# A change to a kernel

A Trainium2 kernel in Tile for eight cores. Each change is traced through the code before it is run; then its result is given, and at the end why.

## The inputs

From the reference program:

~~~python
kernel_name = 'mk_flamingo_gated_d1_seqx_r4_635fb9'
~~~

The reference program's inputs, by name, type and shape, before any split over the cores:

~~~text
x: bfloat16 [32, 128, 512]
ctx_512: bfloat16 [32, 128, 128]
g_xattn: bfloat16 [1]
g_ffn: bfloat16 [1]
L0_xattn_Wq: bfloat16 [2048, 512]
L0_xattn_w_kc_q: bfloat16 [16, 128, 384]
L0_xattn_w_kc_kv: bfloat16 [16, 128, 128]
L0_xattn_W_qr: bfloat16 [16, 384, 64]
L0_xattn_W_kr: bfloat16 [16, 128, 64]
L0_xattn_Wo: bfloat16 [512, 2048]
L0_ffn_router: bfloat16 [512, 8]
L0_ffn_w_up_gate: bfloat16 [8, 512, 704]
L0_ffn_w_down: bfloat16 [8, 352, 512]
L0_ffn_shared_w_up_gate: bfloat16 [512, 2816]
L0_ffn_shared_w_down: bfloat16 [1408, 512]
~~~

## The kernel

This version passes the check below.

~~~python
import numpy as np
import ml_dtypes
import concourse.bass as bass
from concourse import mybir
from concourse.kernels.custom_comms.mesh import tile_mesh_allgather_device
from concourse.libnrt import PhysicalAddress, get_dma_mask_from_physical, logical_to_physical_core_id
F32 = mybir.dt.float32
F16 = mybir.dt.float16
BF16 = mybir.dt.bfloat16
I32 = mybir.dt.int32
U32 = mybir.dt.uint32
ACT = mybir.ActivationFunctionType
ALU = mybir.AluOpType
AX = mybir.AxisListType
GROUPS = [list(range(8))]
NSTAT = 8
NOVF = 7
NBLK = NSTAT + NOVF
CAP = 1280.0
EPS = 1e-5
def input_shard_spec():
    all8 = ("core_a", "core_b", "hbm")
    return {
        "x": (all8, None, None),
        "ctx_512": (all8, None, None),
        "L0_xattn_Wq": (all8, None),
        "L0_xattn_w_kc_q": (all8, None, None),
        "L0_xattn_W_qr": (all8, None, None),
        "L0_xattn_w_kc_kv": (all8, None, None),
        "L0_xattn_Wo": (None, all8),
    }
def _tables():
    inv = 1.0 / 10000.0 ** (np.arange(0, 128, 2, dtype=np.float32) / 128)
    fr = np.arange(128, dtype=np.float32)[:, None] * inv[None]
    sin = np.repeat(np.sin(fr), 2, -1).astype(np.float32)
    cos = np.repeat(np.cos(fr), 2, -1).astype(np.float32)
    sinr = np.concatenate([-sin[:, :64], sin[:, 64:]], -1)
    ident = np.eye(128, dtype=np.float32)
    upper = (np.arange(128)[:, None] < np.arange(128)[None]).astype(np.float32)
    iota8 = np.tile(np.arange(8, dtype=np.float32)[None], (128, 1))
    iota16 = np.tile(np.arange(16, dtype=np.float32)[None], (128, 1))
    stat = np.tile(128.0 * np.arange(8, dtype=np.float32)[None], (128, 1))
    f32 = np.concatenate([cos, sinr, iota8, iota16, stat], 1).astype(np.float32)
    ones = np.ones((128, 128), np.float32)
    f16 = np.concatenate([ident, upper, ones], 1).astype(np.float16)
    mask = np.zeros((8, 16, 8, 8), np.float32)
    for r in range(8):
        mask[r, :, :r, :] = 1.0
    return f32, f16, ident.astype(ml_dtypes.bfloat16), mask.reshape(8, -1)
def _root_route(arm):
    rank = arm.logical % 8
    root = logical_to_physical_core_id(arm.logical - rank, arm.node_id_4, trn_type="TRN2")
    pa = PhysicalAddress.from_phys(root, node_id=arm.node_id_4)
    legal = get_dma_mask_from_physical(arm.pa.phys, root)
    picked = [e for e in range(16) if legal >> e & 1][:8]
    assert len(picked) == 8
    return rank, {"pid": pa.pnc, "routing_id": pa.rid, "dma_engine_mask": sum(1 << e for e in picked)}
def kernel(tc, ins, outs):
    nc = tc.nc
    out = outs[0]
    f32np, f16np, idbf_np, mask_np = _tables()
    c32_d = nc.inline_tensor(f32np, name="c32tab")
    c16_d = nc.inline_tensor(f16np, name="c16tab")
    idb_d = nc.inline_tensor(idbf_np, name="idbtab")
    msk_d = nc.inline_tensor(mask_np, name="msktab")
    def act_copy(o, i):
        return nc.scalar.activation(o, i, ACT.Copy)
    def dve_copy(o, i):
        return nc.vector.tensor_copy(o, i)
    def after(later, earlier):
        tc.add_manual_dep(later.ins, earlier.ins.name, mybir.DependencyInfo(mybir.DependencyClass.Sync, mybir.DependencyReason.DATA), reason="bulk load behind the exchanges")
    with (
        tc.tile_pool(name="per", bufs=1) as per,
        tc.tile_pool(name="wst", bufs=5) as wst,
        tc.tile_pool(name="dr", bufs=1, space=bass.MemoryType.DRAM) as dr,
        tc.psum_pool(name="ps", bufs=1) as psp,
    ):
        nbuf = {"sc": 4, "cx": 2, "tp": 1, "po": 1}
        def ps(shape, dt=F32, tag="sc"):
            return psp.tile(shape, dt, name=f"ps_{tag}", tag=tag, bufs=nbuf[tag])
        pre_cm = tc.tile_pool(name="att", bufs=1)
        att = pre_cm.__enter__()
        at2_cm = tc.tile_pool(name="at2", bufs=2)
        at2 = at2_cm.__enter__()
        pre_cm2 = tc.tile_pool(name="pre", bufs=1)
        pre = pre_cm2.__enter__()
        wkq = pre.tile([128, 2, 384], BF16, name="wkq")
        nc.sync.dma_start(out=wkq[:], in_=ins["L0_xattn_w_kc_q"].rearrange("h k q -> k h q"))
        idb = per.tile([128, 128], BF16, name="idb")
        nc.scalar.dma_start(out=idb[:], in_=idb_d[:, :])
        wqr = pre.tile([128, 2, 3, 64], BF16, name="wqr")
        nc.sync.dma_start(out=wqr[:], in_=ins["L0_xattn_W_qr"].rearrange("h (j q) r -> q h j r", q=128))
        wq = pre.tile([128, 2, 512], BF16, name="wq")
        nc.scalar.dma_start(out=wq[:], in_=ins["L0_xattn_Wq"].rearrange("(h k) d -> k h d", k=128))
        c32 = per.tile([128, 288], F32, name="c32")
        nc.scalar.dma_start(out=c32[:], in_=c32_d[:, :])
        cx = pre.tile([128, 4, 128], BF16, name="cx")
        nc.sync.dma_start(out=cx[:], in_=ins["ctx_512"].rearrange("t p d -> p t d"))
        c16 = per.tile([128, 384], F16, name="c16")
        nc.scalar.dma_start(out=c16[:], in_=c16_d[:, :])
        id16 = c16[:, 0:128]
        upper = c16[:, 128:256]
        ones = c16[:, 256:384]
        cosT = c32[:, 0:128]
        sinT = c32[:, 128:256]
        iota8 = c32[:, 256:264]
        iota16 = c32[:, 264:280]
        stat8 = c32[:, 280:288]
        xb = per.tile([128, 4, 512], BF16, name="xb")
        for t in range(0, 4, 2):
            nc.sync.dma_start(out=xb[:, t:t + 2], in_=ins["x"][t:t + 2].rearrange("t p d -> p t d"))
        wkr = pre.tile([128, 16, 64], BF16, name="wkr")
        nc.scalar.dma_start(out=wkr[:], in_=ins["L0_xattn_W_kr"].rearrange("h d r -> d h r"))
        gsc = per.tile([128, 2], BF16, name="gsc")
        nc.scalar.dma_start(out=gsc[:, 0:1], in_=ins["g_xattn"][:].partition_broadcast(128))
        nc.scalar.dma_start(out=gsc[:, 1:2], in_=ins["g_ffn"][:].partition_broadcast(128))
        wo = pre.tile([128, 4, 256], BF16, name="wo")
        wkv = pre.tile([128, 2, 128], BF16, name="wkv")
        rtr = per.tile([128, 4, 8], BF16, name="rtr")
        msk = per.tile([16, 64], F32, name="msk")
        pid = nc.sync.partition_id()
        mh = per.tile([128, 4], F32, name="mh")
        nc.gpsimd.memset(mh[:], -0.5)
        zt = per.tile([128, 512], F16, name="zt")
        nc.gpsimd.memset(zt[:], 0.0)
        one8 = per.tile([128, 8], F32, name="one8")
        nc.gpsimd.memset(one8[:], 1.0)
        xg = dr.tile([NBLK * 128, 512], F16, name="xg")
        og = dr.tile([NBLK * 128, 512], F16, name="og")
        x1 = per.tile([128, 4, 512], F32, name="x1")
        xn2 = per.tile([128, 4, 512], F16, name="xn2")
        xn2T = per.tile([128, 4, 512], F16, name="xn2T")
        wsu = per.tile([128, 4, 2816], BF16, name="wsu")
        wsd = per.tile([128, 11, 512], BF16, name="wsd")
        th = per.tile([128, 2], F32, name="th")
        def ln_stats(src, st, t):
            nc.vector.bn_stats(st[:, t, 0:6], src)
            nc.vector.bn_aggr(st[:, t, 6:8], st[:, t, 0:6])
        def rstd_of(st, t0, t1):
            nc.vector.tensor_scalar_add(st[:, t0:t1, 8:9], st[:, t0:t1, 7:8], EPS)
            nc.gpsimd.tensor_tensor(st[:, t0:t1, 9:10], st[:, t0:t1, 8:9], mh[:, t0:t1].unsqueeze(2), ALU.pow)
        order_cm = tc.manual_schedule(engines={mybir.EngineType.PE, mybir.EngineType.Activation, mybir.EngineType.DVE, mybir.EngineType.Pool})
        order_cm.__enter__()
        warm = per.tile([128, 8], F32, name="warm")
        nc.scalar.activation(warm[:], one8[:], ACT.Exp)
        kvr = att.tile([128, 4, 128], F16, name="kvr")
        ta = pre.tile([128, 4, 128], F32, name="ta")
        tb = pre.tile([128, 4, 128], F32, name="tb")
        nc.gpsimd.tensor_tensor(ta[:], cx[:], cosT.unsqueeze(1).to_broadcast([128, 4, 128]), ALU.mult)
        wkT = pre.tile([128, 6, 128], BF16, name="wkT")
        pt = ps([128, 6, 128], BF16)
        for h in range(2):
            for j in range(3):
                nc.tensor.transpose(pt[:, h * 3 + j, :], wkq[:, h, j * 128:(j + 1) * 128], idb[:])
        dve_copy(wkT[:], pt[:])
        pp = ps([128, 2, 64])
        for h in range(2):
            for j in range(3):
                nc.tensor.matmul(pp[:, h, :], wkT[:, h * 3 + j, :], wqr[:, h, j, :], start=(j == 0), stop=(j == 2))
        ph = pre.tile([128, 2, 64], F16, name="ph")
        dve_copy(ph[:], pp[:])
        pw = ps([128, 4, 2, 64])
        for c in range(4):
            for h in range(2):
                nc.tensor.matmul(pw[:, c, h, :], wq[:, h, c * 128:(c + 1) * 128], ph[:, h, :], start=True, stop=True)
        wf_m = pre.tile([128, 512], F16, name="wf_m")
        act_copy(wf_m[:], pw[:].rearrange("p c h r -> p (c h r)"))
        wf = pre.tile([128, 8, 512], F16, name="wf")
        tile_mesh_allgather_device(tc, wf[:], wf_m[:], "R p f -> S p R f", replica_groups=GROUPS)
        st1 = pre.tile([128, 4, 10], F32, name="st1")
        xn = pre.tile([128, 4, 512], F16, name="xn")
        xnT = pre.tile([128, 4, 512], F16, name="xnT")
        nc.vector.tensor_tensor(tb[:, :, 0:64], cx[:, :, 64:128], sinT[:, 0:64].unsqueeze(1).to_broadcast([128, 4, 64]), ALU.mult)
        nc.vector.tensor_tensor(tb[:, :, 64:128], cx[:, :, 0:64], sinT[:, 64:128].unsqueeze(1).to_broadcast([128, 4, 64]), ALU.mult)
        ln_stats(xb[:, 0, :], st1, 0)
        nc.vector.tensor_tensor(kvr[:], ta[:], tb[:], ALU.add)
        ln_stats(xb[:, 1, :], st1, 1)
        rstd_of(st1, 0, 2)
        kvT = pre.tile([128, 512], F16, name="kvT")
        pt = ps([128, 512], F16, "tp")
        for b in range(4):
            nc.tensor.transpose(pt[:, b * 128:(b + 1) * 128], kvr[:, b, :], id16)
        gate = dve_copy(kvT[:], pt[:])
        after(nc.sync.dma_start(out=wo[:], in_=ins["L0_xattn_Wo"].rearrange("(c p) k -> p c k", p=128)), gate)
        after(nc.sync.dma_start(out=wkv[:], in_=ins["L0_xattn_w_kc_kv"].rearrange("h k d -> k h d")), gate)
        krT = att.tile([128, 8, 512], F16, name="krT")
        qrT = att.tile([128, 8, 512], F16, name="qrT")
        ln_stats(xb[:, 2, :], st1, 2)
        ln_stats(xb[:, 3, :], st1, 3)
        rstd_of(st1, 2, 4)
        nc.scalar.activation(th[:], gsc[:], ACT.Tanh)
        for p in range(8):
            pk = ps([128, 512], F32, "cx" if p % 3 == 2 else "sc")
            nc.tensor.matmul(pk[:], wkr[:, 2 * p:2 * p + 2, :].rearrange("d h r -> d (h r)"), kvT[:], start=True, stop=True)
            act_copy(krT[:, p, :], pk[:])
        for t in range(4):
            nc.vector.tensor_scalar(xn[:, t, :], xb[:, t, :], st1[:, t, 6:7], st1[:, t, 9:10], ALU.subtract, ALU.mult)
        for cc in range(2):
            pt = ps([128, 2, 512], F16)
            for c2 in range(2):
                c = cc * 2 + c2
                for t in range(4):
                    nc.tensor.transpose(pt[:, c2, t * 128:(t + 1) * 128], xn[:, t, c * 128:(c + 1) * 128], id16)
            (dve_copy if cc == 0 else act_copy)(xnT[:, cc * 2:cc * 2 + 2, :], pt[:])
        woT = pre.tile([128, 2, 512], BF16, name="woT")
        pt = ps([128, 2, 512], BF16)
        for h in range(2):
            for c in range(4):
                nc.tensor.transpose(pt[:, h, c * 128:(c + 1) * 128], wo[:, c, h * 128:(h + 1) * 128], idb[:])
        act_copy(woT[:], pt[:])
        g_m = pre.tile([128, 1024], F16, name="g_m")
        gw = att.tile([128, 8, 1024], F16, name="gw")
        def fold_out():
            for h in range(2):
                pg = ps([128, 512])
                nc.tensor.matmul(pg[:], wkv[:, h, :], woT[:, h, :], start=True, stop=True)
                nc.scalar.activation(g_m[:, h * 512:(h + 1) * 512], pg[:], ACT.Copy, scale=th[:, 0:1])
            tile_mesh_allgather_device(tc, gw[:], g_m[:], "R p f -> S p R f", replica_groups=GROUPS, stream="g")
        def q_rope(p, copy):
            pq = ps([128, 512], F32, "cx")
            for c in range(4):
                nc.tensor.matmul(pq[:], wf[:, p, c * 128:(c + 1) * 128], xnT[:, c, :], start=(c == 0), stop=(c == 3))
            return copy(qrT[:, p, :], pq[:])
        st2 = per.tile([128, 4, 10], F32, name="st2")
        G = [dict() for _ in range(8)]
        B = [dict() for _ in range(4)]
        def scores(i):
            b, q4 = divmod(i, 2)
            sl = slice(b * 128, (b + 1) * 128)
            g = G[i]
            g["ex"] = at2.tile([128, 8, 128], F16, name="ex", bufs=3)
            for n in ("nmx", "sm", "rc"):
                g[n] = at2.tile([128, 8], F32, name=n, bufs=3)
            g["sc"] = [ps([128, 4, 128]), ps([128, 4, 128])]
            for p4 in range(4):
                p = q4 * 4 + p4
                for h2 in range(2):
                    nc.tensor.matmul(g["sc"][h2][:, p4, :], qrT[64 * h2:64 * h2 + 64, p, sl], krT[64 * h2:64 * h2 + 64, p, sl], start=True, stop=True)
        def maxes(i):
            g = G[i]
            for h2 in range(2):
                nc.vector.tensor_reduce(g["nmx"][:, h2 * 4:h2 * 4 + 4], g["sc"][h2][:], AX.X, ALU.max, negate=True)
        def exps(i, h2):
            g = G[i]
            for p4 in range(4):
                s = h2 * 4 + p4
                nc.scalar.activation(g["ex"][:, s, :], g["sc"][h2][:, p4, :], ACT.Exp, bias=g["nmx"][:, s:s + 1], accum_out=g["sm"][:, s:s + 1])
        def normalise(i, h2):
            g = G[i]
            if h2 == 0:
                g["an"] = at2.tile([128, 8, 128], F16, name="an")
            s4 = slice(h2 * 4, h2 * 4 + 4)
            nc.vector.reciprocal(g["rc"][:, s4], g["sm"][:, s4])
            nc.gpsimd.tensor_tensor(g["an"][:, s4, :], g["ex"][:, s4, :], g["rc"][:, s4].unsqueeze(2).to_broadcast([128, 4, 128]), ALU.mult)
        def transposes(i):
            g = G[i]
            pt = ps([128, 8, 128], F16, "tp")
            for s in range(8):
                nc.tensor.transpose(pt[:, s, :], g["an"][:, s, :], id16)
            g["aT"] = at2.tile([128, 8, 128], F16, name="aT")
            dve_copy(g["aT"][:], pt[:])
        def context(i):
            b, q4 = divmod(i, 2)
            g = G[i]
            if q4 == 0:
                B[b]["ct"] = at2.tile([128, 8, 2, 128], F16, name="ct")
            g["pc"] = []
            for hf in range(2):
                pc = ps([128, 4, 128], F32, "cx")
                nc.tensor.matmul(pc[:].rearrange("p a s -> p (a s)"), kvr[:, b, :], g["aT"][:, hf * 4:hf * 4 + 4, :].rearrange("p a s -> p (a s)"), start=True, stop=True)
                g["pc"].append(pc)
        def context_out(i):
            b, q4 = divmod(i, 2)
            for hf in range(2):
                (act_copy if hf or q4 else dve_copy)(B[b]["ct"][:, q4 * 4:q4 * 4 + 4, hf, :], G[i]["pc"][hf][:])
        def outproj(i):
            b, q4 = divmod(i, 2)
            if q4 == 0:
                B[b]["po"] = ps([128, 512], F32, "po")
            for n in range(8):
                p, hf = q4 * 4 + n % 4, n // 4
                nc.tensor.matmul(B[b]["po"][:], B[b]["ct"][:, p, hf, :], gw[:, p, hf * 512:hf * 512 + 512], start=(q4 == 0 and n == 0), stop=(q4 == 1 and n == 7))
        def residual(b):
            nc.vector.tensor_tensor(x1[:, b, :], B[b]["po"][:], xb[:, b, :], ALU.add)
        def ln2(b):
            ln_stats(x1[:, b, :], st2, b)
            rstd_of(st2, b, b + 1)
        def ln_apply(b):
            nc.vector.tensor_scalar(xn2[:, b, :], x1[:, b, :], st2[:, b, 6:7], st2[:, b, 9:10], ALU.subtract, ALU.mult)
        def ln_transpose(b):
            sl = slice(b * 128, (b + 1) * 128)
            pt = ps([128, 4, 128], F16, "tp")
            for c in range(4):
                nc.tensor.transpose(pt[:, c, :], xn2[:, b, c * 128:(c + 1) * 128], id16)
            (dve_copy if b == 3 else act_copy)(xn2T[:, :, sl], pt[:])
        mx = per.tile([128, 4, 8], F32, name="mx")
        mi = per.tile([128, 4, 8], U32, name="mi")
        oh = per.tile([128, 4, 2, 8], F32, name="oh")
        oc = per.tile([128, 9, 8], F16, name="oc")
        nc.gpsimd.memset(oc[:, 0, :], 0.0)
        def logits(t):
            pl = ps([128, 8], F32, "tp")
            for c in range(4):
                nc.tensor.matmul(pl[:], xn2T[:, c, t * 128:(t + 1) * 128], rtr[:, c, :], start=(c == 0), stop=(c == 3))
            nc.vector.max(mx[:, t, :], pl[:])
            nc.vector.max_index(mi[:, t, :], mx[:, t, :], pl[:])
            nc.vector.tensor_tensor(oh[:, t], iota8.unsqueeze(1).to_broadcast([128, 2, 8]), mi[:, t, 0:2].unsqueeze(2).to_broadcast([128, 2, 8]), ALU.is_equal)
            nc.vector.tensor_tensor(oc[:, 5 + t, :], oh[:, t, 0], oh[:, t, 1], ALU.add)
            nc.vector.tensor_tensor(oc[:, t + 1, :], oc[:, t, :], oc[:, 5 + t, :], ALU.add)
        S = [dict() for _ in range(11)]
        def shared_mm(j, s0, s1):
            for kind in (0, 1):
                if s0 == 0:
                    S[j][kind] = ps([128, 512], F32, "cx" if j == 2 else "sc")
                z = S[j][kind]
                o = 1408 * kind + j * 128
                for c in range(4):
                    nc.tensor.matmul(z[:, s0:s1], wsu[:, c, o:o + 128], xn2T[:, c, s0:s1], start=(c == 0), stop=(c == 3))
        W = [None] * NBLK
        late = {}
        def load_block_weights(b, e, eng):
            pool = late["pool"] if b % 8 >= 5 else wst
            wb = pool.tile([128, 4 * 704 + 3 * 512], BF16, name="wb")
            W[b] = wb
            return [
                eng.dma_start(out=wb[:, 0:2816].rearrange("p (c m) -> p c m", c=4), in_=ins["L0_ffn_w_up_gate"][e, :, :].rearrange("o (c p) m -> p (o c) m", p=128)),
                eng.dma_start(out=wb[:, 2816:3840].rearrange("p (c m) -> p c m", c=2), in_=ins["L0_ffn_w_down"][e, 0:256, :].rearrange("o (c p) m -> p (o c) m", p=128)),
                eng.dma_start(out=wb[0:96, 3840:4352], in_=ins["L0_ffn_w_down"][e, 256:352, :].rearrange("o p m -> (o p) m")),
            ]
        for p in range(4):
            gate = q_rope(p, dve_copy)
            if p == 0:
                fold_out()
        bulk = [
            nc.sync.dma_start(out=wsu[:], in_=ins["L0_ffn_shared_w_up_gate"].rearrange("(c p) m -> p c m", p=128)),
            nc.sync.dma_start(out=xg[:, :].rearrange("(b p) f -> p b f", p=128), in_=zt[:].unsqueeze(1).to_broadcast([128, NBLK, 512])),
            nc.sync.dma_start(out=rtr[:], in_=ins["L0_ffn_router"].rearrange("(c p) e -> p c e", p=128)),
            nc.sync.dma_start(out=msk[:], in_=msk_d[bass.ds(pid, 1), :].rearrange("o (p f) -> (o p) f", p=16)),
        ]
        for b in range(5):
            bulk += load_block_weights(b, slice(b, b + 1), nc.sync)
        bulk.append(nc.sync.dma_start(out=wsd[:], in_=ins["L0_ffn_shared_w_down"].rearrange("(j p) n -> p j n", p=128)))
        for load in bulk:
            after(load, gate)
        scores(0)
        maxes(0)
        for p in range(4, 8):
            q_rope(p, dve_copy if p > 4 else act_copy)
        for g in range(10):
            if g >= 4 and g % 2 == 0:
                residual((g - 4) // 2)
            if 1 <= g <= 8:
                transposes(g - 1)
            if g + 1 < 8:
                scores(g + 1)
            if g < 8:
                exps(g, 0)
                normalise(g, 0)
            if 1 <= g <= 8:
                context(g - 1)
            if g + 1 < 8:
                maxes(g + 1)
            if g < 8:
                exps(g, 1)
                normalise(g, 1)
            if 1 <= g <= 8:
                context_out(g - 1)
            if g >= 6 and g % 2 == 0:
                logits((g - 6) // 2)
            if g >= 8:
                shared_mm(g - 8, 0, 256)
            if g >= 5 and g % 2 == 1:
                ln_apply((g - 5) // 2)
            if g >= 2:
                outproj(g - 2)
            if g >= 5 and g % 2 == 1:
                ln_transpose((g - 5) // 2)
            if g >= 4 and g % 2 == 0:
                ln2((g - 4) // 2)
        residual(3)
        ln2(3)
        ln_apply(3)
        for j in range(2):
            shared_mm(j, 256, 384)
        logits(2)
        shared_mm(2, 0, 384)
        ln_transpose(3)
        for j in range(3):
            shared_mm(j, 384, 512)
        pre_cm2.__exit__(None, None, None)
        order_cm.__exit__(None, None, None)
        at2_cm.__exit__(None, None, None)
        pre_cm.__exit__(None, None, None)
        with tc.tile_pool(name="moe", bufs=1) as moe, tc.tile_pool(name="blk", bufs=3) as blk, tc.tile_pool(name="wst2", bufs=3) as wst2:
            late["pool"] = wst2
            for b in range(5, 8):
                load_block_weights(b, slice(b, b + 1), nc.sync)
            hsT = moe.tile([128, 11, 512], F16, name="hsT")
            def shared_act(j, spare_dve=False):
                sg = blk.tile([128, 512], F16, name="sg")
                nc.scalar.activation(sg[:], S[j][0][:], ACT.Silu)
                if spare_dve:
                    su = blk.tile([128, 512], F16, name="su")
                    act_copy(su[:], S[j][1][:])
                    nc.gpsimd.tensor_tensor(hsT[:, j, :], su[:], sg[:], ALU.mult)
                else:
                    nc.vector.tensor_tensor(hsT[:, j, :], S[j][1][:], sg[:], ALU.mult)
            logits(3)
            for j in range(3):
                shared_act(j, True)
            pr = ps([128, 5, 8], F32, "po")
            nc.tensor.matmul(pr[:, 4, :], ones, oc[:, 4, :], start=True, stop=True)
            nc.tensor.matmul(pr[:, 0:4, :].rearrange("p a e -> p (a e)"), ones, oc[:, 0:4, :].rearrange("p a e -> p (a e)"), start=True, stop=False)
            nc.tensor.matmul(pr[:, 0:4, :].rearrange("p a e -> p (a e)"), upper, oc[:, 5:9, :].rearrange("p a e -> p (a e)"), start=False, stop=True)
            shared_mm(3, 0, 512)
            rk = moe.tile([128, 5, 8], F32, name="rk")
            dve_copy(rk[:], pr[:])
            cnt = rk[:, 4, :]
            nb = moe.tile([128, 4, 8], F32, name="nb")
            nc.vector.tensor_scalar(nb[:, 0, :], cnt, 128.0, None, ALU.is_gt)
            for j in range(2, 4):
                nc.vector.scalar_tensor_tensor(nb[:, 0, :], cnt, 128.0 * j, nb[:, 0, :], ALU.is_gt, ALU.add)
            nc.vector.tensor_tensor_scan(nb[:, 1, :], one8[:], nb[:, 0, :], 0.0, ALU.mult, ALU.add)
            nc.vector.tensor_tensor(nb[:, 2, :], nb[:, 1, :], nb[:, 0, :], ALU.subtract)
            nc.vector.tensor_scalar(nb[:, 2, :], nb[:, 2, :], 128.0, 896.0, ALU.mult, ALU.add)
            nc.vector.tensor_tensor(nb[:, 3, :], nb[:, 2, :], stat8, ALU.subtract)
            sl4 = moe.tile([128, 4, 8], F32, name="sl4")
            nc.vector.scalar_tensor_tensor(sl4[:], rk[:, 0:4, :], 127.5, nb[:, 3, :].unsqueeze(1).to_broadcast([128, 4, 8]), ALU.is_ge, ALU.mult)
            nc.vector.tensor_tensor(sl4[:], sl4[:], rk[:, 0:4, :], ALU.add)
            nc.vector.tensor_tensor(sl4[:], sl4[:], stat8.unsqueeze(1).to_broadcast([128, 4, 8]), ALU.add)
            tmp = moe.tile([128, 4, 2, 8], F32, name="tmp")
            nc.vector.tensor_tensor(tmp[:], oh[:], sl4[:].unsqueeze(2).to_broadcast([128, 4, 2, 8]), ALU.mult)
            slf = moe.tile([128, 8], F32, name="slf")
            nc.vector.tensor_reduce(slf[:], tmp[:].rearrange("p t k e -> p (t k) e"), AX.X, ALU.add)
            sli = moe.tile([128, 8], I32, name="sli")
            dve_copy(sli[:], slf[:])
            scat = []
            for t in range(4):
                for k in range(2):
                    i = nc.gpsimd.indirect_dma_start(
                        out=xg[:, :], out_offset=bass.IndirectOffsetOnAxis(ap=sli[:, t * 2 + k:t * 2 + k + 1], axis=0),
                        in_=xn2[:, t, :], in_offset=None)
                    for j in scat:
                        tc.declare_no_dep(i.ins, j.ins, reason="rows of distinct slots")
                    scat.append(i)
            be = moe.tile([128, 8, 8], F32, name="be")
            nc.vector.tensor_tensor(be[:], iota16[:, 0:8].unsqueeze(2).to_broadcast([128, 8, 8]), nb[:, 1, :].unsqueeze(1).to_broadcast([128, 8, 8]), ALU.is_ge)
            bef = moe.tile([128, 8], F32, name="bef")
            nc.vector.tensor_reduce(bef[:], be[:], AX.X, ALU.add)
            bei = moe.tile([128, 8], I32, name="bei")
            nc.vector.tensor_scalar(bei[:], bef[:], 7.0, None, ALU.min)
            shared_act(3, True)
            cm = moe.tile([16, 8], F32, name="cm")
            dve_copy(cm[:], rk[0:16, 4, :])
            call = moe.tile([16, 8, 8], F32, name="call")
            tile_mesh_allgather_device(tc, call[:], cm[:], "R p f -> S p R f", replica_groups=GROUPS)
            for j in range(4, 9):
                shared_mm(j, 0, 512)
                shared_act(j)
            XB, XT, HT = {}, [None] * NBLK, [None] * NBLK
            def load_xg(q):
                n = min(2, NBLK - 2 * q)
                XB[q] = blk.tile([128, 2, 512], F16, name="xgb", bufs=4)
                nc.sync.dma_start(out=XB[q][:, 0:n, :], in_=xg[q * 256:q * 256 + n * 128, :].rearrange("(b p) f -> p b f", p=128))
            def stage_a(b):
                pt = ps([128, 4, 128], F16, "tp")
                for c in range(4):
                    nc.tensor.transpose(pt[:, c, :], XB[b // 2][:, b % 2, c * 128:(c + 1) * 128], id16)
                XT[b] = blk.tile([128, 4, 128], F16, name="xgT")
                dve_copy(XT[b][:], pt[:])
            def stage_b(b):
                wb = W[b]
                pgt = ps([128, 3, 128])
                pup = ps([128, 3, 128])
                for half, pz in ((0, pgt), (1, pup)):
                    for j in range(3):
                        for c in range(4):
                            o = c * 704 + half * 352 + j * 128
                            nc.tensor.matmul(pz[:, j, :], wb[:, o:o + 128], XT[b][:, c, :], start=(c == 0), stop=(c == 3))
                sgb = blk.tile([128, 3, 128], F16, name="sgb")
                nc.scalar.activation(sgb[:], pgt[:], ACT.Silu)
                HT[b] = blk.tile([128, 3, 128], F16, name="hT")
                nc.vector.tensor_tensor(HT[b][:], pup[:], sgb[:], ALU.mult)
            def stage_c(b):
                wb = W[b]
                pd = ps([128, 512], F32, "cx")
                for j in range(3):
                    k = 128 if j < 2 else 96
                    nc.tensor.matmul(pd[:], HT[b][0:k, j, :], wb[0:k, 2816 + j * 512:2816 + (j + 1) * 512], start=(j == 0), stop=(j == 2))
                ob = blk.tile([128, 512], F16, name="ob")
                act_copy(ob[:], pd[:])
                nc.scalar.dma_start(out=og[b * 128:(b + 1) * 128, :], in_=ob[:])
            for q in range(4):
                load_xg(q)
            stage_a(0)
            stage_a(1)
            for b in range(NBLK):
                if b % 2 == 0 and b // 2 + 4 < 8:
                    load_xg(b // 2 + 4)
                if b + 8 < NBLK:
                    j = b
                    e = nc.sync.value_load(bei[0:1, j:j + 1], min_val=0, max_val=7)
                    load_block_weights(b + 8, bass.ds(e, 1), nc.sync)
                stage_b(b)
                if b + 2 < NBLK:
                    stage_a(b + 2)
                if b >= 1:
                    stage_c(b - 1)
            stage_c(NBLK - 1)
            for j in range(9, 11):
                shared_mm(j, 0, 512)
                shared_act(j)
            cmk = moe.tile([16, 8, 8], F32, name="cmk")
            nc.vector.tensor_tensor(cmk[:], call[:], msk[:].rearrange("p (r e) -> p r e", r=8), ALU.mult)
            cps = moe.tile([16, 8], F32, name="cps")
            nc.vector.tensor_reduce(cps[:], cmk[:].rearrange("p r e -> p e r"), AX.X, ALU.add)
            e0 = moe.tile([16, 128], F32, name="e0")
            nc.vector.memset(e0[:], 0.0625)
            pv = ps([128, 8], F32, "po")
            nc.tensor.matmul(pv[:], e0[:], cps[:], start=True, stop=True)
            gp = moe.tile([128, 4, 8], F32, name="gp")
            nc.vector.tensor_tensor(gp[:], rk[:, 0:4, :], pv[:].unsqueeze(1).to_broadcast([128, 4, 8]), ALU.add)
            nc.vector.tensor_scalar(gp[:], gp[:], CAP - 0.5, None, ALU.is_lt)
            nc.vector.tensor_tensor(tmp[:], oh[:], gp[:].unsqueeze(2).to_broadcast([128, 4, 2, 8]), ALU.mult)
            vld = moe.tile([128, 4, 2], F32, name="vld")
            nc.vector.tensor_reduce(vld[:].rearrange("p t k -> p (t k)"), tmp[:].rearrange("p t k e -> p (t k) e"), AX.X, ALU.add)
            dl = moe.tile([128, 4], F32, name="dl")
            nc.vector.tensor_tensor(dl[:], mx[:, :, 0], mx[:, :, 1], ALU.subtract)
            tz = moe.tile([128, 4], F32, name="tz")
            nc.scalar.activation(tz[:], dl[:], ACT.Tanh, scale=0.5)
            wt = moe.tile([128, 4, 2], F32, name="wt")
            nc.vector.tensor_scalar(wt[:, :, 0], tz[:], 0.5, 0.5, ALU.mult, ALU.add)
            nc.vector.tensor_scalar(wt[:, :, 1], tz[:], -0.5, 0.5, ALU.mult, ALU.add)
            nc.vector.tensor_tensor(wt[:], wt[:], vld[:], ALU.mult)
            nc.vector.tensor_scalar(wt[:], wt[:], th[:, 1:2], None, ALU.mult)
            ok = {}
            for t in range(4):
                for k in range(2):
                    ok[t, k] = moe.tile([128, 512], F16, name=f"ok{t}{k}")
                    nc.gpsimd.indirect_dma_start(
                        out=ok[t, k][:], out_offset=None, in_=og[:, :],
                        in_offset=bass.IndirectOffsetOnAxis(ap=sli[:, t * 2 + k:t * 2 + k + 1], axis=0))
            fin = moe.tile([128, 4, 512], BF16, name="fin")
            every = moe.tile([128, 4, 8, 512], BF16, name="every")
            with tc.collective(replica_groups=GROUPS, shared_outs=[every[:]], sems=4) as cc:
                pd = []
                for t in range(4):
                    pd.append(ps([128, 512]))
                    for j in range(11):
                        nc.tensor.matmul(pd[t][:], hsT[:, j, t * 128:(t + 1) * 128], wsd[:, j, :], start=(j == 0), stop=(j == 10))
                for t in range(4):
                    acc = x1[:, t, :]
                    steps = [(pd[t][:], th[:, 1:2]), (ok[t, 0][:], wt[:, t, 0:1]), (ok[t, 1][:], wt[:, t, 1:2])]
                    if t >= 2:
                        steps = steps[1:] + steps[:1]
                    for i, (v, w) in enumerate(steps):
                        nc.vector.scalar_tensor_tensor(acc if i < 2 else fin[:, t, :], v, w, acc, ALU.mult, ALU.add)
                    for arm in tc.SwitchCoreId([mybir.EngineType.Pool, mybir.EngineType.SP]):
                        rank, route = _root_route(arm)
                        cc.remote_dma(every[:, t, rank, :], fin[:, t, :], remote_sem=cc.sems[t], **route)
                        if rank == 0:
                            cc.wait_inc(cc.sems[t], 64, acquire=[every[:, t]])
                            nc.sync.dma_start(out=out.rearrange("(r t) p f -> p r t f", t=4)[:, :, t, :], in_=every[:, t])
~~~

## The check

Each version is built for the chip and then run in the instruction-level simulator with its race detector on. The run must end, and the outputs must be finite and agree with the reference within bounds. A version can fail by a data race, a semaphore race, a deadlock, NaN or inf, wrong values, a read of memory that it has not written, or a refusal by the build. The simulator fills memory that was never written with NaN and refuses most reads of bytes that still belong to an earlier tile. Tile gives a tile its slot at its first write; tiles of one tag take their slots in the order in which the code first writes them, while other ready work may be reordered; a deadlock over slots is found when the kernel is built.

## Change 1, to the kernel above

~~~diff
--- before.py
+++ after.py
@@ -40,7 +40,7 @@
     iota8 = np.tile(np.arange(8, dtype=np.float32)[None], (128, 1))
     iota16 = np.tile(np.arange(16, dtype=np.float32)[None], (128, 1))
     stat = np.tile(128.0 * np.arange(8, dtype=np.float32)[None], (128, 1))
-    f32 = np.concatenate([cos, sinr, iota8, iota16, stat], 1).astype(np.float32)
+    f32 = np.concatenate([cos, sinr, iota8, iota16, stat, 896.0 - stat], 1).astype(np.float32)
     ones = np.ones((128, 128), np.float32)
     f16 = np.concatenate([ident, upper, ones], 1).astype(np.float16)
     mask = np.zeros((8, 16, 8, 8), np.float32)
@@ -92,7 +92,7 @@
         nc.sync.dma_start(out=wqr[:], in_=ins["L0_xattn_W_qr"].rearrange("h (j q) r -> q h j r", q=128))
         wq = pre.tile([128, 2, 512], BF16, name="wq")
         nc.scalar.dma_start(out=wq[:], in_=ins["L0_xattn_Wq"].rearrange("(h k) d -> k h d", k=128))
-        c32 = per.tile([128, 288], F32, name="c32")
+        c32 = per.tile([128, 296], F32, name="c32")
         nc.scalar.dma_start(out=c32[:], in_=c32_d[:, :])
         cx = pre.tile([128, 4, 128], BF16, name="cx")
         nc.sync.dma_start(out=cx[:], in_=ins["ctx_512"].rearrange("t p d -> p t d"))
@@ -106,6 +106,7 @@
         iota8 = c32[:, 256:264]
         iota16 = c32[:, 264:280]
         stat8 = c32[:, 280:288]
+        ovf8 = c32[:, 288:296]
         xb = per.tile([128, 4, 512], BF16, name="xb")
         for t in range(0, 4, 2):
             nc.sync.dma_start(out=xb[:, t:t + 2], in_=ins["x"][t:t + 2].rearrange("t p d -> p t d"))
@@ -273,11 +274,11 @@
             b, q4 = divmod(i, 2)
             for hf in range(2):
                 (act_copy if hf or q4 else dve_copy)(B[b]["ct"][:, q4 * 4:q4 * 4 + 4, hf, :], G[i]["pc"][hf][:])
-        def outproj(i):
+        def outproj(i, n0, n1):
             b, q4 = divmod(i, 2)
-            if q4 == 0:
+            if q4 == 0 and n0 == 0:
                 B[b]["po"] = ps([128, 512], F32, "po")
-            for n in range(8):
+            for n in range(n0, n1):
                 p, hf = q4 * 4 + n % 4, n // 4
                 nc.tensor.matmul(B[b]["po"][:], B[b]["ct"][:, p, hf, :], gw[:, p, hf * 512:hf * 512 + 512], start=(q4 == 0 and n == 0), stop=(q4 == 1 and n == 7))
         def residual(b):
@@ -288,11 +289,11 @@
         def ln_apply(b):
             nc.vector.tensor_scalar(xn2[:, b, :], x1[:, b, :], st2[:, b, 6:7], st2[:, b, 9:10], ALU.subtract, ALU.mult)
         def ln_transpose(b):
-            sl = slice(b * 128, (b + 1) * 128)
-            pt = ps([128, 4, 128], F16, "tp")
+            B[b]["lt"] = ps([128, 4, 128], F16, "tp" if b == 3 else "cx")
             for c in range(4):
-                nc.tensor.transpose(pt[:, c, :], xn2[:, b, c * 128:(c + 1) * 128], id16)
-            (dve_copy if b == 3 else act_copy)(xn2T[:, :, sl], pt[:])
+                nc.tensor.transpose(B[b]["lt"][:, c, :], xn2[:, b, c * 128:(c + 1) * 128], id16)
+        def ln_transpose_out(b):
+            dve_copy(xn2T[:, :, b * 128:(b + 1) * 128], B[b]["lt"][:])
         mx = per.tile([128, 4, 8], F32, name="mx")
         mi = per.tile([128, 4, 8], U32, name="mi")
         oh = per.tile([128, 4, 2, 8], F32, name="oh")
@@ -346,46 +347,59 @@
         maxes(0)
         for p in range(4, 8):
             q_rope(p, dve_copy if p > 4 else act_copy)
-        for g in range(10):
-            if g >= 4 and g % 2 == 0:
+        for g in range(9):
+            even = g % 2 == 0
+            if g >= 4 and even:
                 residual((g - 4) // 2)
-            if 1 <= g <= 8:
+            if g >= 1:
                 transposes(g - 1)
             if g + 1 < 8:
                 scores(g + 1)
             if g < 8:
                 exps(g, 0)
                 normalise(g, 0)
-            if 1 <= g <= 8:
+            if g == 8:
+                shared_mm(0, 0, 256)
+            if g >= 2:
+                outproj(g - 2, 0, 3)
+            if g >= 1:
                 context(g - 1)
             if g + 1 < 8:
                 maxes(g + 1)
+            if g >= 6 and even:
+                ln_transpose_out((g - 6) // 2)
             if g < 8:
                 exps(g, 1)
                 normalise(g, 1)
-            if 1 <= g <= 8:
+            if g >= 1:
                 context_out(g - 1)
-            if g >= 6 and g % 2 == 0:
+            if g >= 6 and even:
                 logits((g - 6) // 2)
-            if g >= 8:
-                shared_mm(g - 8, 0, 256)
-            if g >= 5 and g % 2 == 1:
+            if g >= 5 and not even:
                 ln_apply((g - 5) // 2)
             if g >= 2:
-                outproj(g - 2)
-            if g >= 5 and g % 2 == 1:
+                outproj(g - 2, 3, 8)
+            if g >= 5 and not even:
                 ln_transpose((g - 5) // 2)
-            if g >= 4 and g % 2 == 0:
+            if g >= 4 and even:
                 ln2((g - 4) // 2)
+        ln_apply(2)
+        outproj(7, 0, 8)
         residual(3)
+        ln_transpose(2)
+        ln_transpose_out(2)
         ln2(3)
-        ln_apply(3)
+        shared_mm(1, 0, 256)
         for j in range(2):
             shared_mm(j, 256, 384)
         logits(2)
+        ln_apply(3)
         shared_mm(2, 0, 384)
         ln_transpose(3)
-        for j in range(3):
+        ln_transpose_out(3)
+        shared_mm(0, 384, 512)
+        logits(3)
+        for j in range(1, 3):
             shared_mm(j, 384, 512)
         pre_cm2.__exit__(None, None, None)
         order_cm.__exit__(None, None, None)
@@ -405,7 +419,6 @@
                     nc.gpsimd.tensor_tensor(hsT[:, j, :], su[:], sg[:], ALU.mult)
                 else:
                     nc.vector.tensor_tensor(hsT[:, j, :], S[j][1][:], sg[:], ALU.mult)
-            logits(3)
             for j in range(3):
                 shared_act(j, True)
             pr = ps([128, 5, 8], F32, "po")
@@ -417,23 +430,22 @@
             dve_copy(rk[:], pr[:])
             cnt = rk[:, 4, :]
             nb = moe.tile([128, 4, 8], F32, name="nb")
+            rks = moe.tile([128, 4, 8], F32, name="rks")
+            sl4 = moe.tile([128, 4, 8], F32, name="sl4")
+            tmp = moe.tile([128, 4, 2, 8], F32, name="tmp")
+            sli = moe.tile([128, 8], I32, name="sli")
             nc.vector.tensor_scalar(nb[:, 0, :], cnt, 128.0, None, ALU.is_gt)
+            nc.vector.tensor_tensor(rks[:], rk[:, 0:4, :], stat8.unsqueeze(1).to_broadcast([128, 4, 8]), ALU.add)
             for j in range(2, 4):
                 nc.vector.scalar_tensor_tensor(nb[:, 0, :], cnt, 128.0 * j, nb[:, 0, :], ALU.is_gt, ALU.add)
             nc.vector.tensor_tensor_scan(nb[:, 1, :], one8[:], nb[:, 0, :], 0.0, ALU.mult, ALU.add)
             nc.vector.tensor_tensor(nb[:, 2, :], nb[:, 1, :], nb[:, 0, :], ALU.subtract)
-            nc.vector.tensor_scalar(nb[:, 2, :], nb[:, 2, :], 128.0, 896.0, ALU.mult, ALU.add)
-            nc.vector.tensor_tensor(nb[:, 3, :], nb[:, 2, :], stat8, ALU.subtract)
-            sl4 = moe.tile([128, 4, 8], F32, name="sl4")
+            nc.vector.scalar_tensor_tensor(nb[:, 3, :], nb[:, 2, :], 128.0, ovf8, ALU.mult, ALU.add)
             nc.vector.scalar_tensor_tensor(sl4[:], rk[:, 0:4, :], 127.5, nb[:, 3, :].unsqueeze(1).to_broadcast([128, 4, 8]), ALU.is_ge, ALU.mult)
-            nc.vector.tensor_tensor(sl4[:], sl4[:], rk[:, 0:4, :], ALU.add)
-            nc.vector.tensor_tensor(sl4[:], sl4[:], stat8.unsqueeze(1).to_broadcast([128, 4, 8]), ALU.add)
-            tmp = moe.tile([128, 4, 2, 8], F32, name="tmp")
+            nc.vector.tensor_tensor(sl4[:], sl4[:], rks[:], ALU.add)
             nc.vector.tensor_tensor(tmp[:], oh[:], sl4[:].unsqueeze(2).to_broadcast([128, 4, 2, 8]), ALU.mult)
-            slf = moe.tile([128, 8], F32, name="slf")
-            nc.vector.tensor_reduce(slf[:], tmp[:].rearrange("p t k e -> p (t k) e"), AX.X, ALU.add)
-            sli = moe.tile([128, 8], I32, name="sli")
-            dve_copy(sli[:], slf[:])
+            with nc.allow_low_precision("whole slot numbers below 1920"):
+                nc.vector.tensor_reduce(sli[:], tmp[:].rearrange("p t k e -> p (t k) e"), AX.X, ALU.add)
             scat = []
             for t in range(4):
                 for k in range(2):
~~~

### Trace

1. The hunks, in order.
   - Table: `f32` gains eight columns, `896.0 - stat`.
   - `c32` grows from 288 to 296 columns; `ovf8 = c32[:, 288:296]` is new.
   - `outproj(i, n0, n1)` is split; it touches tag "po", `ct` and `gw`.
   - `ln_transpose` takes its PSUM tile from "cx", or "tp" for b = 3. The copy into `xn2T` moves to `ln_transpose_out`, always on the vector engine.
   - The main loop has 9 trips instead of 10. `shared_mm(0, 0, 256)` moves up within g = 8, and the tail is rewritten with `logits(3)` inside the ordered region.
   - Slot arithmetic: `rks`, the `ovf8` form, and `tensor_reduce` straight into I32 `sli`.

2. Table width: 128 + 128 + 8 + 16 + 8 + 8 = 296, which matches the tile, and one DMA fills all of it. The old offset was 128·d + 896 − stat. The new `scalar_tensor_tensor` gives d·128 + (896 − stat), the same value. Growth is 32 bytes per partition.

3. Does the split `outproj` keep its accumulation? For i = 4 at g = 6, n = 0..2 runs first with start only at n = 0; n = 3..7 follows, with no start. For i = 5, all starts are False and stop comes at n = 7. Matmuls issued between the halves go to other tiles. The Trainium skill's PSUM page says a first matmul clears bits in its own 2 KiB bank only, and live tiles never share a bank, so the "po" sum survives. `ct` for i = g−2 was copied out at trip g−1. The tile `po` for b = 2 is first written at g = 6, after `residual(1)` opens that trip. `outproj(7, 0, 8)` after the loop precedes `residual(3)`. This closes.

4. Can the two "cx" slots lock up? At g = 5, `ln_transpose(0)` takes one. At g = 6, `context(5)` needs two, so its second tile waits for `ln_transpose_out(0)`, a later line on another engine. Vector work ahead of that copy at g = 6:
   - `residual(1)` needs `outproj(3)`, from g = 5.
   - The `aT` copy needs `transposes(5)`, ahead of `context(5)` on TensorE.
   - The reciprocal needs `exps(6, 0)`, whose scores were issued at g = 5.
   - `maxes(7)` needs `scores(7)`, also ahead of `context(5)`.

   None needs `context(5)`, so the copy runs and the slot frees. A first write placed ahead of the old tile's last reader also occurs at `load_block_weights(b + 8, ...)`, where `stage_c(0)` comes one trip later; the chain here is acyclic on its own account. At g = 8 the copy for b = 1 is preceded by `residual(2)`, the `aT(7)` copy and nothing from `context(7)`. No cycle.

5. Who writes `xn2T` before each read? The only writer is now `dve_copy(xn2T[:, :, b * 128:(b + 1) * 128], B[b]["lt"][:])`. In the loop it is called as `ln_transpose_out((g - 6) // 2)` for even g ≥ 6:
   - g = 6: b = 0, columns 0:128.
   - g = 8: b = 1, columns 128:256.
   - After the loop: b = 2, columns 256:384, then b = 3, columns 384:512.

6. Readers inside the loop: `logits(0)` at g = 6 reads 0:128 after the copy of b = 0. `logits(1)` at g = 8 reads 128:256 after the copy of b = 1. Both are covered. The third reader is `if g == 8: shared_mm(0, 0, 256)`.

7. Does `shared_mm(0, 0, 256)` follow both copies? The order of lines at g = 8 is `residual(2)`, `transposes(7)`, `shared_mm(0, 0, 256)`, `outproj(6, 0, 3)`, `context(7)`, `ln_transpose_out(1)`. The matmul operand is `xn2T[:, c, s0:s1]` = columns 0:256 for c = 0..3. Columns 0:128 have been written; columns 128:256 have not, since `ln_transpose_out(1)` comes later in the same trip.

8. Could a dependency or reordering still put the copy first? Tile traces dependencies in the order of the code, so read then write becomes a write-after-read edge: the copy waits for these matmuls. TensorE is also under `manual_schedule`. In the old code the copy was part of `ln_transpose(1)` at g = 7, ahead of the matmul at g = 8; splitting it off removed that write-before-read. No other write of `xn2T` exists: it is a one-use tile of pool `per`, with no memset.

9. Consequence: 2 kinds × 4 chunks of matmuls stream columns never written, 128:256, into `S[0][0]` and `S[0][1]`. They hold the simulator's NaN. The sums pass through Silu to `hsT[:, 0, 128:256]` and then into the down projection for t = 1.

10. The tail: `shared_mm(1, 0, 256)` comes after both copies. `shared_mm(j, 256, 384)` and `logits(2)` follow `ln_transpose_out(2)`. `shared_mm(2, 0, 384)` takes "cx" slots freed by `context_out(7)` and that copy. `logits(3)` follows `ln_transpose_out(3)`, which frees "tp". The only unwritten read is in `shared_mm(0, 0, 256)`.

11. Slot numbers: `tensor_reduce` with an I32 output sits under `nc.allow_low_precision`. Each sum has one non-zero whole term below 1920, exact in the vector engine's fp32 arithmetic. `rks` is written before `sl4` reads it, and `sli` before the scatters.

12. Weighing: the `xn2T` read is fixed by the order of lines and met on every schedule; no other fault was found. The forecast is a read of never-written memory at g = 8, with NaN as its visible trace.

Verdict before the run: it reads memory that it has not written, or goes out of bounds (chance of passing: 3 in 100).

### Result

The version read memory that it had not written, or went out of bounds.

~~~text
concourse.bass_interp.WorkerFailure: Worker process crashed during simulation: 1 (exit code 1), 2 (exit code 1), 3 (exit code 1), 4 (exit code 1), 5 (exit code 1), 6 (exit code 1), 7 (exit code 1), 8 (exit code 1)
Worker 1 raised RuntimeError: Attempt to read data for sbuf tensor xn2T_152 (id: 25) accessed memory that's partially uninitialized
(The other workers' errors are in this exception's `raised`, and on stderr.)
~~~

## Trying a fix

Steps 7 to 9 found it. The message names `xn2T_152` as partially uninitialized: at g = 8 `shared_mm(0, 0, 256)` reads columns 128:256 before `ln_transpose_out(1)` writes them. The repair supplies that write first; moving the copy, not the matmuls, keeps the early shared product.

~~~diff
--- before.py
+++ after.py
@@ -359,4 +359,6 @@
                 exps(g, 0)
                 normalise(g, 0)
+            if g >= 6 and even:
+                ln_transpose_out((g - 6) // 2)
             if g == 8:
                 shared_mm(0, 0, 256)
@@ -367,6 +369,4 @@
             if g + 1 < 8:
                 maxes(g + 1)
-            if g >= 6 and even:
-                ln_transpose_out((g - 6) // 2)
             if g < 8:
                 exps(g, 1)
~~~

Both blocks of `xn2T` are now written before `shared_mm(0, 0, 256)` reads them. The copy needs only transposes issued one trip earlier and now precedes `context(g - 1)`, so the two "cx" slots gain no cycle. No tile or byte is added. What remains is a fault hidden behind the first read, in the rewritten tail or the slot arithmetic; their orders and values check out on paper, so a pass is likely. Chance of passing: 92 in 100.

The patched version passed the check.

The run confirms the order of copy and matmuls, and with it the rewritten tail and slot numbers under this check; the patched version was not run on a chip. The patch cures the fault. The order that it adds is small: the eight shared matmuls at g = 8 now wait for the copy of b = 1, and at g = 6 `maxes(7)` stands behind the moved copy. Calling `ln_transpose_out(1)` at the end of g = 7 in place of the call at g = 8 would also put the write first (not run).

## Why change 1 failed

The deciding rule is that a reader must stand after its writer in the code, because Tile draws its dependencies in that order. Before the change, `ln_transpose(1)` at g = 7 transposed and copied in one call, which protected the matmuls of g = 8. A chip would be harmed: the matmuls would take whatever bytes lie there, and no later `shared_mm` recomputes those columns of `S[0]` (not run).

The trace in hindsight. Step 7 decided it, and step 8 rightly shows why no dependency rescues the read. Step 8 names only half of the cause where it says that splitting the copy off removed the write-before-read: had `shared_mm(0, 0, 256)` kept its old place after `logits(1)`, the moved copy would still have come first. It took both moves. Recounted: 2 kinds × 4 chunks is 8 matmuls; 128 + 128 + 8 + 16 + 8 + 8 = 296.

Step 4 holds for the failing version, and its order still serves: in the patched version the copy for b = 1 has `residual(2)` and the `aT(7)` copy ahead of it in trip g = 8, and neither waits for `context(7)`.

Step 12 is false in "with NaN as its visible trace": the simulator refused the read itself, so the run ended before any NaN could take the path to `hsT` that step 9 draws.

The patched version settles the doubts over "cx", the split "po" sum and the I32 reduce for this check.

To carry over. When a write is moved later or a reader is moved earlier, list for each trip the columns written so far against the columns each reader takes.
